# A change to a kernel

A Trainium2 kernel in raw Bass. Each change is traced through the code before it is run; then its result is given, and at the end why.

## The inputs

From the reference program:

~~~python
kernel_name = 'mk_adj_ffn_d1_adj_r2_bfab72'
_drawn_inputs = setup_inputs
def setup_inputs(seed: int=0):
    np.random.seed(seed)
    _w = jnp.asarray
    def _rec_inputs():
        import jax
        import jax.numpy as jnp
        _gk = jax.random.key(seed)
        x = -0.0002422 + 1 * jax.random.normal(jax.random.fold_in(_gk, 1), (16, 512, 512), jnp.float32)
        _a = jax.random.bernoulli(jax.random.fold_in(_gk, 2), 0.00390625, (16, 512, 512))
        adj = _a.astype(jnp.int32)
        return (x, adj)
    x, adj = _rec_inputs()
    def _L0_gnn_setup():
        import jax, jax.numpy as jnp
        import numpy as np
        IN_DIM = 512
        OUT_DIM = 512
        BATCH = 128
        NUM_OBJS = 100
        key = jax.random.key(seed)
        k1, k2, k3, k4, k5 = jax.random.split(key, 5)
        stdv = 1.0 / np.sqrt(OUT_DIM)
        feature = jax.random.normal(k1, (BATCH, NUM_OBJS, IN_DIM), dtype=jnp.float32)
        graph = jax.random.randint(k2, (BATCH, NUM_OBJS, NUM_OBJS), 0, 2, dtype=jnp.int32)
        weight = jax.random.uniform(k3, (IN_DIM, OUT_DIM), dtype=jnp.float32, minval=-stdv, maxval=stdv)
        wq = jax.random.uniform(k4, (IN_DIM, OUT_DIM), dtype=jnp.float32, minval=-stdv, maxval=stdv)
        wk = jax.random.uniform(k5, (IN_DIM, OUT_DIM), dtype=jnp.float32, minval=-stdv, maxval=stdv)
        return {'feature': feature, 'graph': graph, 'weight': weight, 'wq': wq, 'wk': wk}
    _L0_gnn_all = _L0_gnn_setup()
    _L0_gnn_in = {k: v for k, v in _L0_gnn_all.items() if k in ('weight', 'wq', 'wk')}
    del _L0_gnn_all
    def _L0_ffn_setup():
        import jax, jax.numpy as jnp
        import numpy as np
        D_MODEL = 512
        N_EXPERTS = 8
        CAPACITY = 256
        TOP_K = 2
        BATCH, SEQ = (4, 1024)
        key = jax.random.key(seed)
        k1, k2, k3, k4 = jax.random.split(key, 4)
        x = jax.random.normal(k1, (BATCH, SEQ, D_MODEL), dtype=jnp.float32)
        Wg = jax.random.normal(k2, (D_MODEL, N_EXPERTS), dtype=jnp.float32) * 0.02
        W1 = jax.random.normal(k3, (N_EXPERTS, D_MODEL, CAPACITY), dtype=jnp.float32) * 0.02
        W2 = jax.random.normal(k4, (N_EXPERTS, CAPACITY, D_MODEL), dtype=jnp.float32) * 0.02
        return {'x': x, 'Wg': Wg, 'W1': W1, 'W2': W2}
    _L0_ffn_all = _L0_ffn_setup()
    _L0_ffn_in = {k: v for k, v in _L0_ffn_all.items() if k in ('Wg', 'W1', 'W2')}
    del _L0_ffn_all
    return {'x': x, 'adj': adj, 'L0_gnn_weight': _L0_gnn_in['weight'], 'L0_gnn_wq': _L0_gnn_in['wq'], 'L0_gnn_wk': _L0_gnn_in['wk'], 'L0_ffn_Wg': _L0_ffn_in['Wg'], 'L0_ffn_W1': _L0_ffn_in['W1'], 'L0_ffn_W2': _L0_ffn_in['W2']}
def setup_inputs(seed=0):
    import zlib
    import numpy as np
    out = dict(_drawn_inputs(seed))
    spreads = {}
    factors = {}
    for name, (base, spread) in spreads.items():
        noise = np.random.default_rng([zlib.crc32(name.encode()), seed]).standard_normal(out[name].shape)
        drawn = base * np.exp(spread * noise) if base else spread * noise
        out[name] = jnp.asarray(drawn.astype(out[name].dtype))
    for name, factor in factors.items():
        out[name] = (out[name] * factor).astype(out[name].dtype)
    return out
~~~

## The kernel

This version passes the check below. Parts that the changes do not touch are left out, as marked.

~~~python
from contextlib import ExitStack
import concourse.bass as bass
from concourse import mybir
F32 = mybir.dt.float32
F16 = mybir.dt.float16
I32 = mybir.dt.int32
U32 = mybir.dt.uint32
ALU = mybir.AluOpType
ACT = mybir.ActivationFunctionType
AX = mybir.AxisListType.X
RMAX = bass.bass_isa.ReduceOp.max
P = 128
EPS = 1e-5
SX = 2.0 ** 8
SW = 2.0 ** 8
TO32 = 2.0 ** -11
TO_Y = 1.0 / (32.0 * SW)
# ... lines 18 to 20 left out
def build_program(nc, x, adj, weight, wq, wk, Wg, W1, W2, out):
    B, N, D = x.shape
    E, _, C = W1.shape
    JT = N // P
    KT = D // P
    CT = C // P
    T = B * N
    TILES = B * JT
    ROWS = 256
    SUB = ROWS // P
# ... lines 31 to 40 stand in the diff
    out_v = out.rearrange("b (p j) d -> b p (j d)", j=JT)
    out_rows = out.rearrange("b n d -> (b n) d")
    w1_v = W1.rearrange("e (k p) c -> e p k c", p=P)
    w2_v = W2.rearrange("e (k p) d -> e p k d", p=P)
    with ExitStack() as ctx:
        def sb(name, shape, dt):
            return ctx.enter_context(nc.sbuf_tensor(name, shape, dt))
# ... lines 48 to 51 left out
        ident = sb("ident", [P, P], F32)
        ident16 = sb("ident16", [P, P], F16)
        before = sb("before", [P, P], F16)
        ones16 = sb("ones16", [P, P], F16)
        minus_half = sb("minus_half", [P, JT], F32)
        expert_iota = sb("expert_iota", [P, E], F32)
        WM = sb("WM", [P, 2, KT, D], F16)
        WV = sb("WV", [P, 2, KT, D], F16)
# ... lines 60 to 66 left out
        XBUF = sb("XBUF", [P, RING * SUB * WIDE], F32)
# ... lines 68 to 70 left out
        XN = sb("XN", [P, JT, D], F32)
# ... lines 72 to 76 left out
        RL = sb("RL", [P, 2, N], F32)
# ... lines 78 to 94 left out
        slotf = sb("slotf", [P, 2, JT], F32)
        R = sb("R", [P, E], F32)
# ... lines 97 to 102 stand in the diff
        dump = sb("dump", [P, 1], F32)
        pos0 = sb("pos0", [P, 2, E], F32)
        dpos = sb("dpos", [P, 2, E], F32)
        bad = sb("bad", [P, 2, E], F32)
        total1 = sb("total1", [P, 1], F32)
        cnti = sb("cnti", [P, E], I32)
        ntile = sb("ntile", [P, E], F32)
        tend = sb("tend", [P, E], F32)
        tstart = sb("tstart", [P, E], F32)
        tile_iota = sb("tile_iota", [P, NF], F32)
        TAB = sb("TAB", [P, 2, NT], I32)
        padrow = sb("padrow", [P, 2, E], I32)
        iota_p = sb("iota_p", [P, 2, E], F32)
# ... lines 116 to 118 left out
        to_y = sb("to_y", [P, E], F32)
# ... lines 120 to 144 left out
        eebits = sb("eebits", [P, 2 * E], I32)
        eibits = sb("eibits", [P, 1], I32)
        esc = sb("esc", [P, 1], F32)
        ACC = [pb(f"ACC{j}", [P, 512], F32) for j in range(4)]
        TX = [pb(f"TX{j}", [P, 512], F32) for j in range(2)]
# ... lines 150 to 176 left out
        s_xtl = sem("s_xtl")
        s_mk = sem("s_mk")
        s_mtp = sem("s_mtp")
        s_mkt = sem("s_mkt")
# ... lines 181 to 196 left out
        s_res = sem("s_res")
        s_x1 = sem("s_x1_stored")
# ... lines 199 to 202 left out
        s_x2h = sem("s_x2h")
        s_x2p = sem("s_x2p")
        s_x2t = sem("s_x2t")
        s_x2l = sem("s_x2l")
# ... lines 207 to 215 left out
        s_row = sem("s_row")
        s_pick = sem("s_pick")
        s_slot = sem("s_slot")
        s_sc2 = [sem(f"s_scat{i}") for i in range(2)]
        s_tab = sem("s_tab")
        s_pad = sem("s_pad")
        s_pad_at = sem("s_pad_at")
        s_xf = [sem(f"s_xf{i}") for i in range(RING)]
        s_fp = sem("s_fp")
        s_fh = sem("s_fh")
        s_fl = sem("s_fl")
        s_wx = sem("s_wx")
        s_fr = sem("s_fr")
        s_hp = sem("s_hp")
        s_hh = sem("s_hh")
        s_hl = sem("s_hl")
        s_yp = sem("s_yp")
# ... lines 233 to 237 left out
        s_g0 = sem("s_g0")
        s_ea = sem("s_ea")
        s_eg = sem("s_eg")
        s_es = sem("s_es")
        s_eh = sem("s_eh")
        s_el = sem("s_el")
        WQR = PR[:, :, :, :].rearrange("p a j n -> p (a j n)").bitcast(F32)
        WKR = TT[:, :, :, :].rearrange("p a j n -> p (a j n)").bitcast(F32)
        WVR = VV[:, :, :, :].rearrange("p a j n -> p (a j n)").bitcast(F32)
# ... lines 247 to 253 stand in the diff
        HH = RL[:, :, :].rearrange("p a n -> p (a n)").bitcast(F16).rearrange("p (b a n) -> p b a n", b=2, a=2)
        YF = XTH[:, :, :, :].rearrange("p a j n -> p (a j n)").bitcast(F32).rearrange(
            "p (b s d) -> p b s d", b=2, s=SUB)
        HB = [ACC[0], ACC[1]]
        YB = [[ACC[2], ACC[3]], [MT, RB]]
        WX = WV[:, :, :, :].rearrange("p a k n -> p (a k n)").bitcast(F32)[:, 0:NT * E].rearrange(
            "p (t e) -> p t e", e=E)
        scratch = WM[:, :, :, :].rearrange("p a k n -> p (a k n)").bitcast(F32)
        past, pastn = [scratch[:, a * NF * E:(a + 1) * NF * E].rearrange("p (t e) -> p t e", e=E) for a in range(2)]
# ... lines 263 to 271 stand in the diff
        def tokens(par):
            return X2S[:, par, :, :].bitcast(I32)[:, :, D:D + 1]
        def Xt(par, j):
            return X[:, par, j * D:(j + 1) * D]
        @block.sync
        def _(sp):
            def load_x(b, par, first=False):
                if not first:
                    sp.wait_ge(s_x2h, 4 * (b - 1))
                    settle(sp)
                    sp.wait_ge(s_x1, 16 * (b - 1))
# ... lines 283 to 291 left out
            def load_adj(b, first=False):
# ... lines 293 to 295 left out
                sp.dma_start(ADJ[:, :], adj_v[b]).then_inc(s_adj, 16)
# ... lines 297 to 303 left out
            sp.dma_start(wg_raw[:, :].rearrange("p (k e) -> p k e", k=KT),
                         Wg.rearrange("(k p) e -> p k e", p=P)).then_inc(s_wg, 16)
            load_adj(0, first=True)
# ... lines 307 to 312 stand in the diff
                    load_adj(b + 2)
                if not (last and par == 1):
# ... lines 315 to 320 stand in the diff
            graph(0, 0)
            graph(0, 1)
            graph(1, 0)
            graph(1, 1)
            with sp.Fori(2, B // 2 - 1) as i:
                graph(i, 0)
# ... lines 327 to 347 stand in the diff
            with sp.Fori(NF // RING, NT // RING) as i:
                for q in range(RING):
                    load_rows(RING * i + q, q)
        @block.gpsimd
        def _(pool):
            pool.memset(ident[:, :], 0.0).then_inc(s_const, 1)
            pool.memset(ones16[:, :], 1.0).then_inc(s_const, 1)
            pool.memset(X2S[:, :, :, D:WIDE], 0.0).then_inc(s_const, 1)
# ... lines 356 to 407 left out
            def scatter(r, par):
                pool.wait_ge(s_slot, 2 * (r + 1))
                settle(pool)
                pool.wait_ge(s_gate, 6 * (r + 1))
                settle(pool)
                for j in range(JT):
                    for c in range(2):
                        pool.indirect_dma_start(
                            out=sorted_x, out_offset=bass.IndirectOffsetOnAxis(ap=slot[:, par, c, j:j + 1], axis=0),
                            in_=X2S[:, par, j, :], in_offset=None).then_inc(s_sc2[par], 16)
# ... lines 418 to 439 left out
            with pool.Fori(2, B // 2 - 1) as i:
                graph(i, 0)
                graph(i, 1)
            graph(B // 2 - 1, 0, last=True)
# ... lines 444 to 450 stand in the diff
                        out=sorted_x, out_offset=bass.IndirectOffsetOnAxis(ap=padrow[:, h, e:e + 1], axis=0),
                        in_=pad_rows[:, h, :], in_offset=None).then_inc(s_pad, 16)
            def add_rows(n, q, first=False):
                pool.wait_ge(s_y0, n + 1)
                pool.wait_ge(s_y1, n + 1)
                if not first:
                    pool.wait_ge(s_add[1 - q % 2], 16 * (n - q % 2) + (0 if q % 2 == 0 else 32))
                settle(pool)
                for s in range(SUB):
                    pool.indirect_dma_start(
# ... lines 461 to 472 stand in the diff
                pool.wait_ge(s_add[par], 32 * (NT // 2))
        @block.scalar
        def _(act):
            for t in range(0, 8, 2):
                act.wait_ge(s_wtp, t + 1)
                dst = (WQT if t < 4 else WKT)[:, (t % 4) * D:(t % 4 + 1) * D]
                act.activation(dst, BANKS[t % 6][:, :], ACT.Copy).then_inc(s_wta, 1)
# ... lines 480 to 488 left out
            def xt_high(b, par, tiles=range(JT)):
                for j in tiles:
                    act.wait_ge(s_xtp, 4 * b + j + 1)
                    act.activation(XTH[:, par, :, j * P:(j + 1) * P],
                                   TX[j % 2][:, :].rearrange("p (k n) -> p k n", k=KT), ACT.Copy).then_inc(s_xth, 1)
            def mask_t(b, halves=range(2)):
                for h in halves:
                    act.wait_ge(s_mtp, 2 * b + h + 1)
                    act.activation(MKT[:, 2 * h:2 * h + 2, :].rearrange("p j n -> p (j n)"), MASKB[h],
                                   ACT.Copy).then_inc(s_mkt, 1)
            def x2_t(r, j):
                act.wait_ge(s_x2p, 4 * r + j + 1)
                if not isinstance(r, int) or r > 0 or j >= 2:
                    act.wait_ge(s_lg, 4 * r + j - 1)
                act.activation(X2T[:, j % 2, 0:KT, :], TX[j % 2][:, :].rearrange("p (k n) -> p k n", k=KT),
                               ACT.Copy).then_inc(s_x2t, 1)
# ... lines 505 to 510 stand in the diff
                act.activation(WM[:, 0, k, :], ACC[k][:, :], ACT.Copy, scale=wsc[:, 0:1]).then_inc(s_whi, 1)
            for k in range(KT):
                act.activation(WV[:, 0, k, :], WVR[:, k * D:(k + 1) * D], ACT.Copy, scale=wsc[:, 1:2]).then_inc(s_whi, 1)
# ... lines 514 to 517 left out
            def graph(i, par, last=False):
                b = 2 * i + par
                front = not (last and par == 1)
# ... lines 521 to 548 left out
                for j in range(JT):
# ... lines 550 to 555 left out
                    act.activation(VV[:, 0, j, :], ACC[j][:, :], ACT.Copy, scale=TO32).then_inc(s_vh, 1)
                if routed:
                    gate(b - 1)
                if front:
                    xt_high(b + 1, 1 - par, [0, 1])
# ... lines 561 to 566 stand in the diff
            graph(1, 1)
            with act.Fori(2, B // 2 - 1) as i:
                graph(i, 0)
# ... lines 570 to 586 stand in the diff
                act.wait_ge(s_fr, 3 * (n + 1))
# ... lines 588 to 599 stand in the diff
                    if not (last and q == RING - 1):
                        rows_high(n + 1, (q + 1) % 2)
                    hidden(n, q % 2)
                    result(n - 1, (q - 1) % RING)
# ... lines 604 to 608 left out
        def _(dve):
# ... lines 610 to 692 left out
            def x2_low(r, j):
                dve.wait_ge(s_x2t, 4 * r + j + 1)
                dve.tensor_tensor(X2T[:, j % 2, KT:2 * KT, :], TX[j % 2][:, :].rearrange("p (k n) -> p k n", k=KT),
                                  X2T[:, j % 2, 0:KT, :], ALU.subtract).then_inc(s_x2l, 1)
# ... lines 697 to 721 left out
            ef = ebits[:, :].bitcast(F32)
# ... lines 723 to 726 left out
            for k in range(KT):
# ... lines 728 to 730 left out
                dve.scalar_tensor_tensor(out=WM[:, 1, k, :], in0=ACC[k][:, :], scalar=wsc[:, 0:1],
                                         in1=WM[:, 0, k, :], op0=ALU.mult, op1=ALU.subtract).then_inc(s_wlo, 1)
            for k in range(KT):
                dve.wait_ge(s_whi, KT + k + 1)
                dve.scalar_tensor_tensor(out=WV[:, 1, k, :], in0=WVR[:, k * D:(k + 1) * D], scalar=wsc[:, 1:2],
                                         in1=WV[:, 0, k, :], op0=ALU.mult, op1=ALU.subtract).then_inc(s_wlo, 1)
            dve.wait_ge(s_whi, 2 * KT + 1)
            dve.scalar_tensor_tensor(out=WG[:, 1, :, :].rearrange("p k e -> p (k e)"), in0=wg_raw[:, :],
# ... lines 739 to 744 stand in the diff
            largest(0)
            def graph(i, par, last=False):
                b = 2 * i + par
                front = not (last and par == 1)
                routed = not isinstance(b, int) or b > 0
                def weight_scale():
                    dve.wait_ge(s_eg, b + 1)
                    dve.tensor_scalar(emx[:, :], emxa[:, :], 2.0 ** -60, 2.0 ** 60, ALU.max,
                                      ALU.min).then_inc(s_es, 1)
                    dve.wait_ge(s_es, 4 * b + 1)
# ... lines 755 to 809 left out
                for j in range(JT):
# ... lines 811 to 813 left out
                    if j == 3 and routed:
                        route(b - 1)
                    dve.wait_ge(s_vh, 4 * b + j + 1)
                    dve.scalar_tensor_tensor(out=VV[:, 1, j, :], in0=ACC[j][:, :], scalar=TO32, in1=VV[:, 0, j, :],
# ... lines 818 to 826 stand in the diff
                    if j == 1 and routed:
                        place(b - 1, 1 - par, i - 1 + par)
                    if j == 2 and front:
# ... lines 830 to 835 left out
            with dve.Fori(2, B // 2 - 1) as i:
                graph(i, 0)
# ... lines 838 to 916 stand in the diff
                    dve.wait_ge(s_y0, n - RING + 1)
                    dve.wait_ge(s_add[q % 2], 16 * (n - RING - q % 2) + 32)
                settle(dve)
                dve.tensor_copy(token[:, q, :].unsqueeze(2), XF[:, q, :, :].bitcast(I32)[:, :, D:D + 1]).then_inc(s_fr, 1)
                dve.tensor_tensor(gsel[:, q, :, :], XF[:, q, :, D + 1:D + 1 + E],
                                  WX[:, bass.ds(n, 1), :].broadcast_to([P, SUB, E]), ALU.mult).then_inc(s_fr, 1)
                dve.wait_ge(s_fr, 3 * n + 2)
                settle(dve)
                dve.tensor_reduce(fr[:, q, :], gsel[:, q, :, :], AX, ALU.add).then_inc(s_fr, 1)
            def result(n, q, again=True):
                if again:
                    dve.wait_ge(s_add[q % 2], 16 * (n - q % 2))
                dve.wait_ge(s_fr, 3 * (n + 1))
# ... lines 930 to 943 stand in the diff
                        rows_low(n + 1, (q + 1) % 2)
# ... lines 945 to 951 stand in the diff
        @block.tensor
        def _(pe):
            def product(bank, left, right, terms, arrive=None):
                last = None
                for k in range(terms):
                    if arrive is not None:
                        arrive(k)
                    for n, (a, c) in enumerate(((0, 0), (0, 1), (1, 0))):
                        last = pe.matmul(bank, left(a, k), right(c, k), start=(k == 0 and n == 0),
# ... lines 961 to 983 left out
            def xt(b, tiles=range(JT)):
                for j in tiles:
# ... lines 986 to 992 left out
                    for k in range(KT):
                        mm = pe.transpose(TX[j % 2][:, k * P:(k + 1) * P], XN[:, j, k * P:(k + 1) * P], ident[:, :])
                    mm.then_inc(s_xtp, 1)
            def mask_t(b, halves=range(2)):
                pe.wait_ge(s_mk, b + 1)
                cols = MK[:, :].rearrange("p (n m j) -> p n j m", n=JT, j=JT)
                for h in halves:
                    if h == 1:
                        pe.wait_ge(s_xtl, 4 * (b + 1))
                    for j in range(2):
                        for n in range(JT):
                            o = j * N + n * P
                            mm = pe.transpose(MASKB[h][:, o:o + P], cols[:, n, 2 * h + j, :], ident16[:, :])
                    mm.then_inc(s_mtp, 1)
            def x2_t(r, par, j, b=None):
                pe.wait_ge(s_x2h, 4 * r + j + 1)
                if j >= 2:
                    pe.wait_ge(s_x2l, 4 * r + j - 1)
                elif b is not None:
                    pe.wait_ge(s_xtl, 4 * b + 3 + j)
# ... lines 1013 to 1019 stand in the diff
            def logits(r, j):
                pe.wait_ge(s_x2l, 4 * r + j + 1)
                if j == 0 and (not isinstance(r, int) or r > 0):
                    pe.wait_ge(s_lgc, r)
                    pe.wait_ge(s_row, 2 * r)
                product(RB[:, j * E:(j + 1) * E], lambda a, k: X2T[:, j % 2, a * KT + k, :],
                        lambda c, k: WG[:, c, k, :], KT).then_inc(s_lg, 1)
            def positions(r):
                pe.wait_ge(s_ohs, r + 1)
                out0 = 64
                pe.matmul(RB[:, out0:out0 + JT * E], before[:, :], OHS[:, :, :].rearrange("p j e -> p (j e)"),
                          start=True, stop=False, skip_group_check=True)
                for j in range(JT):
                    for later in range(j + 1, JT + 1):
# ... lines 1034 to 1039 stand in the diff
            def graph(i, par, last=False):
                b = 2 * i + par
                front = not (last and par == 1)
                XA = (XTH[:, par], XTL[:, par])
                pe.wait_ge(s_xtl, 4 * (b + 1))
                for j in range(JT):
                    if isinstance(b, int) and b == 0:
                        pass
                    else:
                        pe.wait_ge(s_res, 4 * b - 3 + j)
# ... lines 1050 to 1075 left out
                for j in range(JT):
# ... lines 1077 to 1079 left out
                    if j == 0 and front:
                        xt(b + 1, [2, 3])
                    if j == 0 and routed:
# ... lines 1083 to 1088 stand in the diff
            graph(1, 1)
            with pe.Fori(2, B // 2 - 1) as i:
                graph(i, 0)
# ... lines 1092 to 1113 stand in the diff
                if not isinstance(n, int) or n > 1:
                    pe.wait_ge(s_hl, n - 1)
                settle(pe)
                W = (W1H, W1L)
                w = e * (KT * C)
                for m in range(CT):
                    mm = product(HB[par][:, m * ROWS:(m + 1) * ROWS],
                                 lambda a, k: W[a][:, :, :].rearrange("p e n -> p (e n)")[
                                     :, bass.ds(w + (k * C + m * P), P)],
                                 lambda c, k: XFT[:, par, c, k, :], KT)
                mm.then_inc(s_hp, 1)
            def expert_out(n, q, e):
                par = q % 2
                pe.wait_ge(s_hh, n + 1)
                pe.wait_ge(s_hl, n + 1)
                W = (W2H, W2L)
                w = e * (CT * D)
                for s in range(SUB):
                    if not isinstance(n, int) or n > 1:
                        pe.wait_ge((s_y0, s_y1)[s], n - 1)
                    product(YB[par][s][:, :],
                            lambda a, m: HH[:, par, a, m * ROWS + s * P:m * ROWS + (s + 1) * P],
                            lambda c, m: W[c][:, :, :].rearrange("p e n -> p (e n)")[:, bass.ds(w + m * D, D)],
# ... lines 1137 to 1155 stand in the diff
_OUTS = [((16, 512, 512), 'float32')]
def kernel(**inputs):
# ... lines 1158 to 1174 left out
~~~

## The check

Each version is built for the chip and then run in the instruction-level simulator with its race detector on. The run must end, and the outputs must be finite and agree with the reference within bounds. A version can fail by a data race, a semaphore race, a deadlock, NaN or inf, wrong values, a read of memory that it has not written, or a refusal by the build. The simulator fills memory that was never written with NaN and refuses most reads of bytes that still belong to an earlier tile. The race detector takes semaphore waits and drains, with what follows from them, as order. Queue order serves between TensorE's matmuls and transposes, except in the row-tile case below; on another engine it does not order a compute instruction's write after an earlier compute instruction's read, whatever the distance. It also counts as data races, when nothing orders them, two engines on one PSUM bank and 32-partition quadrant, reads included; two matmuls from different row tiles of one tiling mode into one bank and quadrant; and two Pool instructions in which different Q7 cores both read or both write the same 16 partitions, the cores being counted from each operand's start partition. A wait on an engine's compute instruction covers its earlier compute instructions. Most reads of SBUF or PSUM bytes last written under another tensor's name are refused, padding included.

## Change 1, to the kernel above

~~~diff
--- before.py
+++ after.py
@@ -31,10 +31,12 @@
     REGION = T + ROWS
     NF = 2 * T // ROWS
     NT = NF + E
+    EARLY = 8
     RING = 4
     META = 16
     WIDE = D + META
     assert JT == 4 and KT == 4 and CT == 2 and E == 8 and B % 2 == 0 and NF % RING == 0 and E % RING == 0
+    assert EARLY == 2 * RING and (2 * (T - 2 * N) - E * (ROWS - 1)) // ROWS >= EARLY
     sorted_x = nc.dram_tensor("sorted_x", [E * REGION + P, WIDE], F32).ap()
     x_v = x.rearrange("b (p j) d -> b p (j d)", j=JT)
     adj_v = adj.rearrange("b (p j) m -> b p (j m)", j=JT)
@@ -97,6 +99,8 @@
         base = sb("base", [P, E], F32)
         earlier = sb("earlier", [P, E, E], F32)
         cnt = sb("cnt", [P, E], F32)
+        taken = sb("taken", [P, E], F32)
+        rest = sb("rest", [P, E], F32)
         few = sb("few", [P, E], F32)
         oh0 = sb("oh0", [P, 2, E], F32)
         cex0 = sb("cex0", [P, 2, E], F32)
@@ -247,7 +251,7 @@
         WQT = W2H[:, E - 4:E, :].rearrange("p e n -> p (e n)").bitcast(F32)
         WKT = W2L[:, E - 4:E, :].rearrange("p e n -> p (e n)").bitcast(F32)
         BANKS = ACC + TX
-        X = XBUF[:, 0:2 * JT * D].rearrange("p (b n) -> p b n", b=2)
+        X = XBUF[:, :].rearrange("p (b n) -> p b n", b=2)[:, :, 0:JT * D]
         XF = XBUF[:, :].rearrange("p (q s n) -> p q s n", q=RING, s=SUB)
         XFT = XN[:, :, :].rearrange("p j d -> p (j d)").bitcast(F16).rearrange(
             "p (b a k n) -> p b a k n", b=2, a=2, k=KT)
@@ -263,9 +267,10 @@
         tin, tex, tst, trow, valid = [scratch[:, (2 * E + a) * NF:(2 * E + a + 1) * NF] for a in range(5)]
         tmpee = scratch[:, (2 * E + 6) * NF:(2 * E + 6) * NF + E * E].rearrange("p (a b) -> p a b", b=E)
         MASKB = [MT[:, :].bitcast(F16), TX[0][:, :].bitcast(F16)]
-        N_TAB = 20
+        N_EARLY = 22
+        N_TAB = N_EARLY + 22
         N_PAD = 9
-        N_WX = 8
+        N_WX = 5
         block = ctx.enter_context(nc.Block())
         def settle(engine):
             engine.sem_inc(s_passed, 1)
@@ -307,6 +312,15 @@
             load_x(1, 1, first=True)
             sp.dma_start(wraw[:, :].rearrange("p (k c) -> p k c", k=KT), w1_v[0]).then_inc(s_wr, 16)
             load_adj(1)
+            def load_rows(n, q, free=True):
+                row = sp.value_load(TAB[0:1, 1, bass.ds(n, 1)], min_val=0, max_val=E * REGION - ROWS)
+                if free:
+                    sp.wait_ge(s_fp, SUB * (n - RING + 1))
+                    settle(sp)
+                    sp.wait_ge(s_fr, 3 * (n - RING + 1))
+                    settle(sp)
+                src = sorted_x[bass.ds(row, ROWS), :].rearrange("(s p) n -> p s n", s=SUB)
+                sp.dma_start(XF[:, q], src).then_inc(s_xf[q], 16)
             def graph(i, par, last=False):
                 b = 2 * i + par
                 if not last:
@@ -315,6 +329,14 @@
                     if not (isinstance(b, int) and b == 0):
                         load_x(b + 1, 1 - par)
                     load_weights(i + par, 1 - par, b + 1)
+                if last and par == 1:
+                    sp.wait_ge(s_x2h, 4 * (B - 1))
+                    sp.wait_ge(s_x1, 16 * (B - 1))
+                    sp.wait_ge(s_tab, N_EARLY)
+                    for h in range(2):
+                        sp.wait_ge(s_sc2[h], 2 * JT * 16 * (B // 2 - 1))
+                    load_rows(0, 0, free=False)
+                    load_rows(1, 1, free=False)
                 sp.wait_ge(s_res, 4 * (b + 1))
                 settle(sp)
                 sp.dma_start(out_v[b], X[:, par, :]).then_inc(s_x1, 16)
@@ -327,21 +349,14 @@
                 graph(i, 1)
             graph(B // 2 - 1, 0, last=True)
             graph(B // 2 - 1, 1, last=True)
-            def load_rows(n, q, free=True):
-                row = sp.value_load(TAB[0:1, 1, bass.ds(n, 1)], min_val=0, max_val=E * REGION - ROWS)
-                if free:
-                    sp.wait_ge(s_fp, SUB * (n - RING + 1))
-                    settle(sp)
-                    sp.wait_ge(s_fr, 3 * (n - RING + 1))
-                    settle(sp)
-                src = sorted_x[bass.ds(row, ROWS), :].rearrange("(s p) n -> p s n", s=SUB)
-                sp.dma_start(XF[:, q], src).then_inc(s_xf[q], 16)
+            sp.wait_ge(s_x2h, 4 * B)
+            sp.wait_ge(s_x1, 16 * B)
+            for n in range(2, EARLY):
+                load_rows(n, n % RING, free=n >= RING)
             for par in range(2):
                 sp.wait_ge(s_sc2[par], 2 * JT * 16 * (B // 2))
             sp.wait_ge(s_tab, N_TAB)
-            for q in range(RING):
-                load_rows(q, q, free=False)
-            with sp.Fori(1, NF // RING) as i:
+            with sp.Fori(EARLY // RING, NF // RING) as i:
                 for q in range(RING):
                     load_rows(RING * i + q, q)
             sp.wait_ge(s_pad, 2 * E * 16)
@@ -444,7 +459,6 @@
             graph(B // 2 - 1, 1, last=True)
             layernorm_scale(B - 1, 1)
             rows(B - 1, 1, B // 2 - 1)
-            scatter(B - 1, 1)
             def pad(e):
                 for h in range(2):
                     pool.indirect_dma_start(
@@ -461,12 +475,15 @@
                         out=out_rows, out_offset=bass.IndirectOffsetOnAxis(ap=token[:, q, s:s + 1], axis=0),
                         in_=YF[:, q % 2, s, :], in_offset=None, compute_op=ALU.add).then_inc(s_add[q % 2], 16)
             pool.wait_ge(s_x1, 16 * B)
-            for n in range(E):
-                add_rows(n, n % RING, first=n == 0)
-                if n == 0:
-                    pool.wait_ge(s_pad_at, N_PAD)
-                pad(n)
-            with pool.Fori(E // RING, NT // RING) as i:
+            add_rows(0, 0, first=True)
+            scatter(B - 1, 1)
+            for n in range(1, RING):
+                add_rows(n, n)
+            pool.wait_ge(s_pad_at, N_PAD)
+            for e in range(E):
+                add_rows(RING + e, e % RING)
+                pad(e)
+            with pool.Fori((RING + E) // RING, NT // RING) as i:
                 for q in range(RING):
                     add_rows(RING * i + q, q)
             for par in range(2):
@@ -505,6 +522,11 @@
             def gate(r):
                 act.wait_ge(s_dl, r + 1)
                 act.activation(gx[:, :], DL[:, :], ACT.Exp, scale=k_gate[:, 0:1]).then_inc(s_gexp, 1)
+            def rows_high(n, par):
+                for s in range(SUB):
+                    act.wait_ge(s_fp, SUB * n + s + 1)
+                    act.activation(XFT[:, par, 0, :, s * P:(s + 1) * P],
+                                   TX[s][:, :].rearrange("p (k n) -> p k n", k=KT), ACT.Copy).then_inc(s_fh, 1)
             xn_tiles(0, 0)
             act.wait_ge(s_sc, 4)
             for k in range(KT):
@@ -561,6 +583,8 @@
                     mask_t(b + 1, [0])
                     xt_high(b + 1, 1 - par, [2, 3])
                     mask_t(b + 1, [1])
+                else:
+                    rows_high(0, 0)
             graph(0, 0)
             graph(0, 1)
             graph(1, 0)
@@ -570,17 +594,9 @@
                 graph(i, 1)
             graph(B // 2 - 1, 0, last=True)
             graph(B // 2 - 1, 1, last=True)
-            for j in range(JT):
-                x2_t(B - 1, j)
-            gate(B - 1)
             def hidden(n, par):
                 act.wait_ge(s_hp, n + 1)
                 act.activation(HH[:, par, 0, :], HB[par][:, :], ACT.Relu).then_inc(s_hh, 1)
-            def rows_high(n, par):
-                for s in range(SUB):
-                    act.wait_ge(s_fp, SUB * n + s + 1)
-                    act.activation(XFT[:, par, 0, :, s * P:(s + 1) * P],
-                                   TX[s][:, :].rearrange("p (k n) -> p k n", k=KT), ACT.Copy).then_inc(s_fh, 1)
             def result(n, q, again=True):
                 if again:
                     act.wait_ge(s_add[q % 2], 16 * (n - q % 2))
@@ -588,12 +604,23 @@
                 act.wait_ge(s_yp, 2 * n + 1)
                 act.activation(YF[:, q % 2, 0, :], YB[q % 2][0][:, :], ACT.Copy,
                                scale=fr[:, q, 0:1]).then_inc(s_y0, 1)
-            rows_high(0, 0)
-            for n in range(RING):
-                rows_high(n + 1, (n + 1) % 2)
-                hidden(n, n % 2)
-                if n > 0:
-                    result(n - 1, n - 1, again=n > 2)
+            rows_high(1, 1)
+            hidden(0, 0)
+            hidden(1, 1)
+            x2_t(B - 1, 0)
+            x2_t(B - 1, 1)
+            result(0, 0, again=False)
+            x2_t(B - 1, 2)
+            x2_t(B - 1, 3)
+            rows_high(2, 0)
+            gate(B - 1)
+            hidden(2, 0)
+            rows_high(3, 1)
+            rows_high(4, 0)
+            result(1, 1, again=False)
+            act.wait_ge(s_yp, 4)
+            hidden(3, 1)
+            result(2, 2)
             def tiles(i, last=False):
                 for q in range(RING):
                     n = RING * i + q
@@ -739,6 +766,100 @@
                                      scalar=wsc[:, 2:3], in1=WG[:, 0, :, :].rearrange("p k e -> p (k e)"),
                                      op0=ALU.mult, op1=ALU.subtract).then_inc(s_wlo, 1)
             xt_low(0, 0)
+            def rows_low(n, par):
+                for s in range(SUB):
+                    dve.wait_ge(s_fh, SUB * n + s + 1)
+                    dve.tensor_tensor(XFT[:, par, 1, :, s * P:(s + 1) * P],
+                                      TX[s][:, :].rearrange("p (k n) -> p k n", k=KT),
+                                      XFT[:, par, 0, :, s * P:(s + 1) * P], ALU.subtract).then_inc(s_fl, 1)
+            def chain(signal, count, done=0):
+                at = [done]
+                def step(instruction):
+                    at[0] += 1
+                    assert at[0] <= count
+                    instruction.then_inc(signal, 1)
+                    dve.wait_ge(signal, at[0])
+                return step
+            def over(small, outer):
+                return small[:, :].unsqueeze(1).broadcast_to([P, outer, E])
+            def along(t, count):
+                return t[:, 0:count].unsqueeze(2).broadcast_to([P, count, E])
+            def full_tiles(step):
+                step(dve.tensor_tensor(cnt[:, :], R[:, :], base[:, :], ALU.subtract))
+                step(dve.tensor_copy(cnti[:, :], cnt[:, :]))
+                step(dve.tensor_scalar(cnti[:, :], cnti[:, :], ROWS.bit_length() - 1, None, ALU.logical_shift_right))
+                step(dve.tensor_copy(ntile[:, :], cnti[:, :]))
+            def first_tiles(step):
+                step(dve.tensor_tensor(tmpee[:, :, :], earlier[:, :, :], over(ntile, E), ALU.mult))
+                step(dve.tensor_reduce(tstart[:, :], tmpee[:, :, :], AX, ALU.add))
+                step(dve.tensor_tensor(tend[:, :], tstart[:, :], ntile[:, :], ALU.add))
+            def tiles_experts(step, tiles, count):
+                few_past, few_pastn = past[:, 0:count, :], pastn[:, 0:count, :]
+                step(dve.tensor_tensor(few_past, along(tiles, count), over(tend, count), ALU.is_ge))
+                step(dve.tensor_tensor(few_pastn, few_past, over(ntile, count), ALU.mult))
+                step(dve.tensor_reduce(tex[:, 0:count], few_past, AX, ALU.add))
+                step(dve.tensor_reduce(tst[:, 0:count], few_pastn, AX, ALU.add))
+            def early_table():
+                dve.wait_ge(s_row, 2 * (B - 2))
+                step = chain(s_tab, N_EARLY)
+                full_tiles(step)
+                first_tiles(step)
+                tiles_experts(step, tile_iota, EARLY)
+                step(dve.tensor_tensor(trow[:, 0:EARLY], tile_iota[:, 0:EARLY], tst[:, 0:EARLY], ALU.subtract))
+                step(dve.tensor_scalar(trow[:, 0:EARLY], trow[:, 0:EARLY], float(ROWS), None, ALU.mult))
+                step(dve.scalar_tensor_tensor(out=TAB[:, 1, 0:EARLY], in0=tex[:, 0:EARLY], scalar=float(REGION),
+                                              in1=trow[:, 0:EARLY], op0=ALU.mult, op1=ALU.add))
+                step(dve.tensor_copy(TAB[:, 0, 0:EARLY], tex[:, 0:EARLY]))
+                dve.wait_ge(s_es, 4 * B)
+                ef = eebits[:, :].bitcast(F32)
+                step(dve.tensor_tensor(to_y[:, :], ef[:, 0:E], ef[:, E:2 * E], ALU.mult))
+                step(dve.tensor_scalar(to_y[:, :], to_y[:, :], TO_Y, None, ALU.mult))
+                step(dve.tensor_tensor(past[:, 0:EARLY, :], along(tex, EARLY), over(expert_iota, EARLY), ALU.is_equal))
+                step(dve.tensor_tensor(WX[:, 0:EARLY, :], past[:, 0:EARLY, :], over(to_y, EARLY), ALU.mult))
+                step(dve.tensor_reduce(taken[:, :], past[:, 0:EARLY, :].rearrange("p t e -> p e t"), AX, ALU.add))
+                step(dve.tensor_scalar(rest[:, :], taken[:, :], float(ROWS), None, ALU.mult))
+                step(dve.tensor_tensor(rest[:, :], rest[:, :], base[:, :], ALU.add))
+            def table():
+                dve.wait_ge(s_row, 2 * B)
+                late = NF - EARLY
+                step = chain(s_tab, N_TAB, N_EARLY)
+                full_tiles(step)
+                step(dve.tensor_copy(TAB[:, 0, NF:NT], expert_iota[:, :]))
+                step(dve.scalar_tensor_tensor(out=TAB[:, 1, NF:NT], in0=ntile[:, :], scalar=float(ROWS),
+                                              in1=base[:, :], op0=ALU.mult, op1=ALU.add))
+                step(dve.tensor_tensor(ntile[:, :], ntile[:, :], taken[:, :], ALU.subtract))
+                first_tiles(step)
+                step(dve.tensor_scalar(total1[:, :], tend[:, E - 1:E], -1.0, None, ALU.add))
+                step(dve.tensor_scalar(tin[:, 0:late], tile_iota[:, 0:late], total1[:, 0:1], None, ALU.min))
+                tiles_experts(step, tin, late)
+                step(dve.tensor_tensor(trow[:, 0:late], tin[:, 0:late], tst[:, 0:late], ALU.subtract))
+                step(dve.tensor_tensor(past[:, 0:late, :], along(tex, late), over(expert_iota, late), ALU.is_equal))
+                step(dve.tensor_tensor(pastn[:, 0:late, :], past[:, 0:late, :], over(rest, late), ALU.mult))
+                step(dve.tensor_reduce(tst[:, 0:late], pastn[:, 0:late, :], AX, ALU.add))
+                step(dve.scalar_tensor_tensor(out=TAB[:, 1, EARLY:NF], in0=trow[:, 0:late], scalar=float(ROWS),
+                                              in1=tst[:, 0:late], op0=ALU.mult, op1=ALU.add))
+                step(dve.tensor_copy(TAB[:, 0, EARLY:NF], tex[:, 0:late]))
+            def padding():
+                dve.wait_ge(s_g0, 2)
+                step = chain(s_pad_at, N_PAD)
+                step(dve.tensor_scalar(dump[:, :], iota_p[:, 0, 0:1], float(E * REGION), None, ALU.add))
+                step(dve.tensor_scalar(few[:, :], cnt[:, :], float(ROWS), None, ALU.is_lt))
+                step(dve.tensor_tensor(bad[:, :, :], oh0[:, :, :], over(few, 2), ALU.mult))
+                step(dve.tensor_tensor(dpos[:, :, :], cex0[:, :, :], over(few, 2), ALU.mult))
+                step(dve.tensor_tensor(pos0[:, :, :], iota_p[:, :, :], dpos[:, :, :], ALU.subtract))
+                step(dve.tensor_tensor(pos0[:, :, :], pos0[:, :, :], over(R, 2), ALU.add))
+                step(dve.tensor_scalar(dpos[:, :, :], pos0[:, :, :], -1.0, dump[:, 0:1], ALU.mult, ALU.add))
+                step(dve.tensor_tensor(dpos[:, :, :], dpos[:, :, :], bad[:, :, :], ALU.mult))
+                step(dve.tensor_tensor(padrow[:, :, :], pos0[:, :, :], dpos[:, :, :], ALU.add))
+            def factor_table():
+                late = NF - EARLY
+                step = chain(s_wx, N_WX)
+                step(dve.tensor_scalar(valid[:, 0:late], tile_iota[:, 0:late], total1[:, 0:1], None, ALU.is_le))
+                step(dve.tensor_tensor(past[:, 0:late, :], past[:, 0:late, :], along(valid, late), ALU.mult))
+                step(dve.tensor_tensor(WX[:, EARLY:NF, :], past[:, 0:late, :], over(to_y, late), ALU.mult))
+                step(dve.tensor_tensor(tmpee[:, :, :], expert_iota[:, :].unsqueeze(2).broadcast_to([P, E, E]),
+                                       over(expert_iota, E), ALU.is_equal))
+                step(dve.tensor_tensor(WX[:, NF:NT, :], tmpee[:, :, :], over(to_y, E), ALU.mult))
             def largest(b):
                 dve.wait_ge(s_wr, 16 * (b + 1))
                 dve.tensor_reduce(emx[:, :], wraw[:, :], AX, ALU.max, apply_absolute_value=True).then_inc(s_ea, 1)
@@ -818,9 +939,13 @@
                                              op0=ALU.mult, op1=ALU.subtract).then_inc(s_vl, 1)
                 if front:
                     xt_low(b + 1, 1 - par, [0, 1])
+                else:
+                    early_table()
                 for j in range(JT):
                     if j == 1 and front:
                         xt_low(b + 1, 1 - par, [2, 3])
+                    if j == 2 and not front:
+                        rows_low(0, 0)
                     dve.wait_ge(s_op, 4 * b + j + 1)
                     dve.scalar_tensor_tensor(out=Xt(par, j), in0=ACC[j][:, :], scalar=g_res[:, 0:1], in1=Xt(par, j),
                                              op0=ALU.mult, op1=ALU.add).then_inc(s_res, 1)
@@ -838,79 +963,10 @@
                 graph(i, 1)
             graph(B // 2 - 1, 0, last=True)
             graph(B // 2 - 1, 1, last=True)
-            for j in range(JT):
-                x2_low(B - 1, j)
-            route(B - 1)
-            place(B - 1, 1, B // 2 - 1)
-            def chain(signal, count):
-                done = [0]
-                def step(instruction):
-                    done[0] += 1
-                    assert done[0] <= count
-                    instruction.then_inc(signal, 1)
-                    dve.wait_ge(signal, done[0])
-                return step
-            def over(small, outer):
-                return small[:, :].unsqueeze(1).broadcast_to([P, outer, E])
-            dve.wait_ge(s_row, 2 * B)
-            step = chain(s_tab, N_TAB)
-            step(dve.tensor_tensor(cnt[:, :], R[:, :], base[:, :], ALU.subtract))
-            step(dve.tensor_copy(cnti[:, :], cnt[:, :]))
-            step(dve.tensor_scalar(cnti[:, :], cnti[:, :], ROWS.bit_length() - 1, None, ALU.logical_shift_right))
-            step(dve.tensor_copy(ntile[:, :], cnti[:, :]))
-            step(dve.tensor_tensor(tmpee[:, :, :], earlier[:, :, :], over(ntile, E), ALU.mult))
-            step(dve.tensor_reduce(tstart[:, :], tmpee[:, :, :], AX, ALU.add))
-            step(dve.tensor_tensor(tend[:, :], tstart[:, :], ntile[:, :], ALU.add))
-            step(dve.tensor_scalar(total1[:, :], tend[:, E - 1:E], -1.0, None, ALU.add))
-            step(dve.tensor_scalar(tin[:, :], tile_iota[:, :], total1[:, 0:1], None, ALU.min))
-            step(dve.tensor_tensor(past[:, :, :], tin[:, :].unsqueeze(2).broadcast_to([P, NF, E]), over(tend, NF),
-                                   ALU.is_ge))
-            step(dve.tensor_tensor(pastn[:, :, :], past[:, :, :], over(ntile, NF), ALU.mult))
-            step(dve.tensor_reduce(tex[:, :], past[:, :, :], AX, ALU.add))
-            step(dve.tensor_reduce(tst[:, :], pastn[:, :, :], AX, ALU.add))
-            step(dve.tensor_tensor(trow[:, :], tin[:, :], tst[:, :], ALU.subtract))
-            step(dve.tensor_scalar(trow[:, :], trow[:, :], float(ROWS), None, ALU.mult))
-            step(dve.scalar_tensor_tensor(out=trow[:, :], in0=tex[:, :], scalar=float(REGION), in1=trow[:, :],
-                                          op0=ALU.mult, op1=ALU.add))
-            step(dve.tensor_copy(TAB[:, 0, 0:NF], tex[:, :]))
-            step(dve.tensor_copy(TAB[:, 1, 0:NF], trow[:, :]))
-            step(dve.tensor_copy(TAB[:, 0, NF:NT], expert_iota[:, :]))
-            step(dve.scalar_tensor_tensor(out=TAB[:, 1, NF:NT], in0=ntile[:, :], scalar=float(ROWS), in1=base[:, :],
-                                          op0=ALU.mult, op1=ALU.add))
-            dve.wait_ge(s_g0, 2)
-            step = chain(s_pad_at, N_PAD)
-            step(dve.tensor_scalar(dump[:, :], iota_p[:, 0, 0:1], float(E * REGION), None, ALU.add))
-            step(dve.tensor_scalar(few[:, :], cnt[:, :], float(ROWS), None, ALU.is_lt))
-            step(dve.tensor_tensor(bad[:, :, :], oh0[:, :, :], over(few, 2), ALU.mult))
-            step(dve.tensor_tensor(dpos[:, :, :], cex0[:, :, :], over(few, 2), ALU.mult))
-            step(dve.tensor_tensor(pos0[:, :, :], iota_p[:, :, :], dpos[:, :, :], ALU.subtract))
-            step(dve.tensor_tensor(pos0[:, :, :], pos0[:, :, :], over(R, 2), ALU.add))
-            step(dve.tensor_scalar(dpos[:, :, :], pos0[:, :, :], -1.0, dump[:, 0:1], ALU.mult, ALU.add))
-            step(dve.tensor_tensor(dpos[:, :, :], dpos[:, :, :], bad[:, :, :], ALU.mult))
-            step(dve.tensor_tensor(padrow[:, :, :], pos0[:, :, :], dpos[:, :, :], ALU.add))
-            ef = eebits[:, :].bitcast(F32)
-            step = chain(s_wx, N_WX)
-            step(dve.tensor_tensor(to_y[:, :], ef[:, 0:E], ef[:, E:2 * E], ALU.mult))
-            step(dve.tensor_scalar(to_y[:, :], to_y[:, :], TO_Y, None, ALU.mult))
-            step(dve.tensor_tensor(past[:, :, :], tex[:, :].unsqueeze(2).broadcast_to([P, NF, E]),
-                                   over(expert_iota, NF), ALU.is_equal))
-            step(dve.tensor_scalar(valid[:, :], tile_iota[:, :], total1[:, 0:1], None, ALU.is_le))
-            step(dve.tensor_tensor(past[:, :, :], past[:, :, :], valid[:, :].unsqueeze(2).broadcast_to([P, NF, E]),
-                                   ALU.mult))
-            step(dve.tensor_tensor(WX[:, 0:NF, :], past[:, :, :], over(to_y, NF), ALU.mult))
-            step(dve.tensor_tensor(tmpee[:, :, :], expert_iota[:, :].unsqueeze(2).broadcast_to([P, E, E]),
-                                   over(expert_iota, E), ALU.is_equal))
-            step(dve.tensor_tensor(WX[:, NF:NT, :], tmpee[:, :, :], over(to_y, E), ALU.mult))
             def hidden(n, par):
                 dve.wait_ge(s_hh, n + 1)
                 dve.scalar_tensor_tensor(out=HH[:, par, 1, :], in0=HB[par][:, :], scalar=0.0, in1=HH[:, par, 0, :],
                                          op0=ALU.max, op1=ALU.subtract).then_inc(s_hl, 1)
-            def rows_low(n, par):
-                for s in range(SUB):
-                    dve.wait_ge(s_fh, SUB * n + s + 1)
-                    dve.tensor_tensor(XFT[:, par, 1, :, s * P:(s + 1) * P],
-                                      TX[s][:, :].rearrange("p (k n) -> p k n", k=KT),
-                                      XFT[:, par, 0, :, s * P:(s + 1) * P], ALU.subtract).then_inc(s_fl, 1)
             def factors(n, q, turn):
                 dve.wait_ge(s_xf[q], turn)
                 if not isinstance(n, int) or n >= RING:
@@ -930,14 +986,28 @@
                 dve.wait_ge(s_yp, 2 * n + 2)
                 dve.tensor_scalar(YF[:, q % 2, 1, :], YB[q % 2][1][:, :], fr[:, q, 1:2], None,
                                   ALU.mult).then_inc(s_y1, 1)
-            rows_low(0, 0)
-            for n in range(RING):
-                rows_low(n + 1, (n + 1) % 2)
-                hidden(n, n % 2)
-                if n > 0:
-                    result(n - 1, n - 1, again=n > 2)
-                factors(n, n, 16)
-            def tiles(i, last=False):
+            rows_low(1, 1)
+            hidden(0, 0)
+            hidden(1, 1)
+            x2_low(B - 1, 0)
+            x2_low(B - 1, 1)
+            factors(0, 0, 16)
+            result(0, 0, again=False)
+            x2_low(B - 1, 2)
+            x2_low(B - 1, 3)
+            route(B - 1)
+            rows_low(2, 0)
+            hidden(2, 0)
+            rows_low(3, 1)
+            place(B - 1, 1, B // 2 - 1)
+            rows_low(4, 0)
+            factors(1, 1, 16)
+            result(1, 1, again=False)
+            hidden(3, 1)
+            factors(2, 2, 16)
+            result(2, 2)
+            factors(3, 3, 16)
+            def tiles(i, last=False, between=(None,) * RING):
                 for q in range(RING):
                     n = RING * i + q
                     if not (last and q == RING - 1):
@@ -945,7 +1015,10 @@
                     hidden(n, q % 2)
                     result(n - 1, (q - 1) % RING)
                     factors(n, q, 16 * (i + 1))
-            with dve.Fori(1, NT // RING - 1) as i:
+                    if between[q]:
+                        between[q]()
+            tiles(1, between=(table, padding, factor_table, None))
+            with dve.Fori(2, NT // RING - 1) as i:
                 tiles(i)
             tiles(NT // RING - 1, last=True)
             result(NT - 1, RING - 1)
@@ -1013,7 +1086,7 @@
                     if j == 0:
                         pe.wait_ge(s_mkt, 2 * (b + 1))
                 else:
-                    pe.wait_ge(s_mkt, 2 * B)
+                    pe.wait_ge(s_fl, SUB * 2)
                 for k in range(KT):
                     mm = pe.transpose(TX[j % 2][:, k * P:(k + 1) * P], X2S[:, par, j, k * P:(k + 1) * P], ident[:, :])
                 mm.then_inc(s_x2p, 1)
@@ -1034,6 +1107,14 @@
                         mm = pe.matmul(RB[:, out0 + later * E:out0 + (later + 1) * E], ones16[:, :], OHS[:, j, :],
                                        start=False, stop=(j == JT - 1), skip_group_check=True)
                 mm.then_inc(s_pos, 1)
+            def rows_t(n, q, turn):
+                pe.wait_ge(s_xf[q], turn)
+                for s in range(SUB):
+                    if not isinstance(n, int) or n > 0:
+                        pe.wait_ge(s_fl, SUB * (n - 1) + s + 1)
+                    for k in range(KT):
+                        mm = pe.transpose(TX[s][:, k * P:(k + 1) * P], XF[:, q, s, k * P:(k + 1) * P], ident[:, :])
+                    mm.then_inc(s_fp, 1)
             xt(0)
             mask_t(0)
             pe.wait_ge(s_wlo, 2 * KT + 1)
@@ -1083,6 +1164,11 @@
                         positions(b - 1)
                     if j == 1 and front:
                         mask_t(b + 1, [1])
+                    if j == 2 and not front:
+                        pe.wait_ge(s_xtl, 4 * B)
+                        pe.wait_ge(s_mkt, 2 * B)
+                        pe.wait_ge(s_x2l, 4 * (B - 1))
+                        rows_t(0, 0, 16)
             graph(0, 0)
             graph(0, 1)
             graph(1, 0)
@@ -1092,22 +1178,6 @@
                 graph(i, 1)
             graph(B // 2 - 1, 0, last=True)
             graph(B // 2 - 1, 1, last=True)
-            for j in range(JT):
-                x2_t(B - 1, 1, j)
-                logits(B - 1, j)
-            positions(B - 1)
-            pe.wait_ge(s_x2l, 4 * B)
-            pe.wait_ge(s_el, B)
-            pe.wait_ge(s_row, 2 * B)
-            pe.wait_ge(s_tab, N_TAB)
-            def rows_t(n, q, turn):
-                pe.wait_ge(s_xf[q], turn)
-                for s in range(SUB):
-                    if not isinstance(n, int) or n > 0:
-                        pe.wait_ge(s_fl, SUB * (n - 1) + s + 1)
-                    for k in range(KT):
-                        mm = pe.transpose(TX[s][:, k * P:(k + 1) * P], XF[:, q, s, k * P:(k + 1) * P], ident[:, :])
-                    mm.then_inc(s_fp, 1)
             def hidden(n, q, e):
                 par = q % 2
                 pe.wait_ge(s_fl, SUB * (n + 1))
@@ -1137,19 +1207,44 @@
                             CT).then_inc(s_yp, 1)
             def expert(n):
                 return pe.value_load(TAB[0:1, 0, bass.ds(n, 1)], min_val=0, max_val=E - 1)
-            def tiles(i, first=False, last=False):
-                es = [None if first else expert(RING * i - 1)] + [expert(RING * i + q) for q in range(RING)]
+            def tiles(i, last=False):
+                es = [expert(RING * i + q) for q in range(-1, RING)]
                 for q in range(RING):
                     n = RING * i + q
                     if not (last and q == RING - 1):
                         rows_t(n + 1, (q + 1) % RING, 16 * (i + 1) + (16 if q == RING - 1 else 0))
                     hidden(n, q, es[q + 1])
-                    if not (first and q == 0):
-                        expert_out(n - 1, (q - 1) % RING, es[q])
+                    expert_out(n - 1, (q - 1) % RING, es[q])
                 return es[RING]
-            rows_t(0, 0, 16)
-            tiles(0, first=True)
-            with pe.Fori(1, NT // RING - 1) as i:
+            pe.wait_ge(s_el, B)
+            pe.wait_ge(s_tab, N_EARLY)
+            e0, e1, e2, e3 = [expert(n) for n in range(RING)]
+            rows_t(1, 1, 16)
+            pe.wait_ge(s_res, 4 * (B - 1) + 2)
+            hidden(0, 0, e0)
+            hidden(1, 1, e1)
+            x2_t(B - 1, 1, 0)
+            x2_t(B - 1, 1, 1)
+            pe.wait_ge(s_res, 4 * B)
+            expert_out(0, 0, e0)
+            logits(B - 1, 0)
+            logits(B - 1, 1)
+            x2_t(B - 1, 1, 2)
+            x2_t(B - 1, 1, 3)
+            logits(B - 1, 2)
+            logits(B - 1, 3)
+            rows_t(2, 2, 16)
+            hidden(2, 2, e2)
+            rows_t(3, 3, 16)
+            positions(B - 1)
+            hidden(3, 3, e3)
+            rows_t(4, 0, 32)
+            pe.wait_ge(s_row, 2 * B)
+            expert_out(1, 1, e1)
+            expert_out(2, 2, e2)
+            tiles(1)
+            pe.wait_ge(s_tab, N_TAB)
+            with pe.Fori(2, NT // RING - 1) as i:
                 tiles(i)
             expert_out(NT - 1, RING - 1, tiles(NT // RING - 1, last=True))
 _INS = ['x', 'adj', 'L0_gnn_weight', 'L0_gnn_wq', 'L0_gnn_wk', 'L0_ffn_Wg', 'L0_ffn_W1', 'L0_ffn_W2']
~~~

### Trace

1. The diff, in order.
   - Constants: EARLY=8 and an assert. (2·7168 − 8·255)//256 = 48, which is ≥ 8.
   - New SBUF tensors `taken` and `rest`, 32 bytes each per partition.
   - `X` becomes two halves of XBUF, each 2112 wide and used 0:2048.
   - N_EARLY=22, N_TAB=44, N_WX=5.
   - SP: `load_rows` moves up. Rows 0 and 1 load inside graph(15), 2..7 after it, the rest from n=8.
   - Pool: scatter(15) follows add_rows(0); pads go with adds 4..11.
   - ACT, DVE, PE: rows 0 enters graph(15); the router of batch 15 interleaves with tiles 0..4; the table splits in two.

2. Geometry. NF=64, NT=72. An XF slot is 2·528 = 1056 floats. Slots 0,1 are columns 0..2112, holding X parity 0 at 0..2048. Slots 2,3 hold parity 1. Loads 0 and 1 therefore touch only batch 14's X, while batch 15 keeps its own.

3. Are batch 14's readers finished? SP waits `s_x2h` 60 and `s_x1` 240, the same counts that `load_x(b)` uses to reuse a slot, with b=16. Store 15 is issued only later, so 240 can come only from stores 0..14. Slots 2,3 wait for 64 and 256.

4. Can the early tiles be incomplete? `early_table` waits `s_row` 28, and place(14) comes later, at j==1 of the same DVE stream, so R covers batches 0..13. SP waits 128·7 = 896 on each scatter semaphore, meaning scatters 0..13. Scatter 14 goes to rows past that R, so its bytes are disjoint from whole tiles below R. Could scatter 14 help reach 896? It needs X2S parity 0 rewritten after scatter 12; that wait is in left-out lines.

5. Chain counts.
   - Early: 4+3+4, then trow, trow, TAB, TAB, to_y, to_y, past, WX, taken, rest, rest = 22.
   - Late: 4+2+1+3+2+4, then trow, past, pastn, tst, TAB, TAB = 22, ending at 44.
   - Padding makes 9 and factors 5. All agree.

6. Table values. Early row = 256·(t − tst) + tex·REGION. Late: TAB[NF:NT] is formed from the full `ntile` before `taken` is subtracted; row = 256·(tin − tst) + base + 256·taken. `past` is one-hot then, and `factor_table` reuses it; `padding` touches no scratch. An expert with no late tile is skipped by `is_ge`. Clamped tiles get `valid` 0. The numbers hold.

7. Does `early_table` destroy live weights? scratch lies in WM, WX in WV. DVE has waited `s_vh` 4b+4, which ACT gives from ACC[3] of the V product. If the WM product precedes V, as the layout suggests (those lines are left out), both are dead. tmpee ends at 1408+64 = 1472 of 2048 floats.

8. The self-wait `s_es` ≥ 64 needs `weight_scale` of batch 15 earlier in DVE order. Its call is left out, so it stays an exposure, not a finding.

9. rows_t(0) at j==2 writes TX[0], TX[1]. Earlier readers: `s_xtl` 64, `s_mkt` 32, `s_x2l` 60 cover transposes, mask and router. It awaits SP's load, which needs s_tab 22, and DVE finishes that before its j loop. ACT reaches rows_high(0,0) after its V work; DVE waits for it at j==2. No cycle is visible.

10. The TX sequence after the graph. rows_t(1) waits s_fl 1,2. x2_t(15,0/1) wait s_fl 4; x2_t 2/3 wait s_x2l 61,62. rows_t(2) waits only s_fl 3,4, so is x2_t 2/3 still being read? logits(15,2) and logits(15,3) wait s_x2l 63 and 64 just before it, and that closes the bank reuse.

11. ACC banks. hidden(0), hidden(1) write ACC[0], ACC[1] after s_res 62; expert_out(0) writes ACC[2], ACC[3] after 64. expert_out(1) writes MT, RB after s_row 32, so place(15) has read RB. s_mkt 32 was waited for before.

12. HH and XFT reuse. ACT hidden(2,0) rewrites HH[0] after s_hp 3, which PE gives after expert_out(0). hidden(3,1) is issued on PE before expert_out(1), so s_hp 4 would not protect HH[1]; `act.wait_ge(s_yp, 4)` does. rows_high(2,0) waits s_fp 5, after hidden(0); rows_high(3,1) follows hidden(1); rows_high(4,0) follows hidden(2). hidden(4,0) waits s_hp 5, after expert_out(2).

13. Deadlock by hand.
   - PE: rows1, hid0, hid1, x2t0,1, out0, lg0,1, x2t2,3, lg2,3, rows2, hid2, rows3, positions, hid3, rows4, out1, out2.
   - ACT x2_t(15,2) needs s_lg 61, and PE reaches it without ACT's later work.
   - ACT result(0) needs s_fr 3; factors(0) follows x2_low(1), already fed.
   - gate(15) follows rows_high(2), which needs no route(15).
   - DVE place(15) follows rows_low(3), and PE issues positions right after rows_t(3).
   - Load 4 needs s_fp 2, s_fr 3; load 5 needs s_fr 6 from factors(1), needed first in tiles(1). Load 7 needs s_fr 12 from factors(3).

14. tiles(1). At q=3 PE needs s_xf[0] 48, load 8, so SP needs s_tab 44 and scatter counts 1024. DVE runs `table` after q=0, fed by PE's q=0. Scatter(15) follows add_rows(0). PE reads experts 3..7, all in the early table, and waits 44 only afterwards.

15. Pool. add_rows(1) waits s_add[0] 32. Adds 0..3 precede the wait for s_pad_at 9. DVE reaches `padding` after result(4), which needs s_add[0] 64 from adds 0 and 2. result(6) needs 96, including add 4, which is after the pads' table. n = 4..11 with q = n%4, then Fori from 3. SP still awaits all 16 pads before n=64. The store of batch 15 is complete (`s_x1` 256) before any accumulate.

16. Same-engine hazards on DVE. Every table step waits for its own count, so R's read completes before place(14) writes it, and WX[8:] is complete before the loop reads it. factors(4..7) read only WX[4:8]. `fr` and `token` keep their waits on s_y0 and s_add. result(2) retains the wait 32, while results 0 and 1 are first uses of YF, whose XTH readers PE has passed.

17. Weighing. No fault is established. The riskiest new accesses are HH[1] at hidden(3), closed by s_yp 4, and TX at rows_t(2), closed by logits' s_x2l waits. What remains uncertain sits in left-out lines: where `weight_scale` runs and hidden readers of XN and RL. The forecast is a pass.

Verdict before the run: it passes the check (chance of passing: 79 in 100).

### Result

The version passed the check.

## Why change 1 passed

A near version failed with a data race:

~~~text
RaceCondition: Single-core race (core 0)
WRITE(RL) without proper synchronization with prior op READ(RL) which is PE instruction #4982, but this WRITE is only synchronized with PE instructions through #4972.
Prior Instruction I-7775 :  PE Matmult out=[dt.float32@MT_set:[[512, 128], [1, 512]]] in=[dt.float16@W2L_set:R[PE_tmp_7773][[8192, 128], [1, 512]], dt.float16@RL_set+1024:[[2048, 128], [1, 128]]] start_tensor_calc=False stop_tensor_calc=False tile_size=(128, 128) tile_position=(0, 0) 
[cut]
~~~

From that version to this one:

~~~diff
--- before.py
+++ after.py
@@ -269,5 +269,5 @@
         MASKB = [MT[:, :].bitcast(F16), TX[0][:, :].bitcast(F16)]
         N_EARLY = 22
-        N_TAB = N_EARLY + 23
+        N_TAB = N_EARLY + 22
         N_PAD = 9
         N_WX = 5
@@ -617,7 +617,8 @@
             hidden(2, 0)
             rows_high(3, 1)
-            hidden(3, 1)
             rows_high(4, 0)
             result(1, 1, again=False)
+            act.wait_ge(s_yp, 4)
+            hidden(3, 1)
             result(2, 2)
             def tiles(i, last=False):
@@ -1000,8 +1001,8 @@
             rows_low(3, 1)
             place(B - 1, 1, B // 2 - 1)
-            hidden(3, 1)
             rows_low(4, 0)
             factors(1, 1, 16)
             result(1, 1, again=False)
+            hidden(3, 1)
             factors(2, 2, 16)
             result(2, 2)
~~~

PE now issues `hidden(3, 3, e3)` before `expert_out(1, 1, e1)`. Both tiles use half 1 of HH. So `act.wait_ge(s_hp, n + 1)`, at 4, no longer implies that tile 1's read of HH is over. ACT's added `act.wait_ge(s_yp, 4)` restores that order: each `expert_out` gives two increments, so 4 requires both products of tile 1. The code's reuse of HH sets this rule: its last PE reader must be waited for before the rewrite.

The near version had ACT's `hidden(3, 1)` right after `rows_high(3, 1)`; the only s_yp wait before it was the one for 1 in `result(0, 0, again=False)`, which covers nothing of tile 1. Its message names a PE read of `RL_set+1024` with output `MT_set`. HH is a view of RL, HH[1, 0] starts at element 1024, and `YB[1][0]` is MT. That is tile 1's first output product, reading for s = 0, m = 0. The writer is not named. ACT's `HH[:, par, 0, :]` is likely, since DVE writes from element 1536.

On DVE, `hidden(3, 1)` now follows `result(1, 1, again=False)`, which waits for s_yp 4. Its s_hh 4 also follows ACT's protected write. In the near version neither gave this order.

On a chip. No chip run of this version is shown, and a pass in the simulator leaves that open.

The trace in hindsight. Step 12 decided it: it saw `hidden(3)` ahead of `expert_out(1)` on PE and found the s_yp wait that covers HH[1]. The recounts agree: 22 + 22 = 44 table steps, 128·7 = 896, s_xf[0] at 48 for load 8, s_add[0] at 64 for result(4).

Steps 4, 7 and 8 rested in part on left-out lines: the X2S rewrite wait, the order of the WM and V products, and the place of `weight_scale`. The pass settles those doubts for the simulator only. Step 12 named only ACT's wait; DVE's side, through s_hh 4 and result(1), went unstated.

To carry over. When a software pipeline is reordered so that a later tile's producing matmul precedes an earlier tile's consuming matmul, recheck each buffer the two tiles share: the producer's semaphore no longer covers the old reader, so the rewrite needs a wait that covers that reader.
